# A change to a kernel

A Trainium2 kernel in raw Bass. Each change is traced through the code before it is run; then its result is given, and at the end why.

## The kernel

This version passes the check below.

~~~python
import concourse.bass as bass
from concourse import mybir
from contextlib import ExitStack
BATCH, DIM, TABLES = 512, 128, 26
FIELDS = TABLES + 1
PAIRS = FIELDS * (FIELDS - 1) // 2
HID1, HID2 = 512, 256
P = 128
TILES = BATCH // P
PAD = 32
QUADS = P // PAD
SLOTS = FIELDS - 1
KZ = -(-SLOTS // QUADS)
M1, M2 = HID1 // P, HID2 // P
ONEHOT = [18, 20, 23, 24, 26]
NOH = len(ONEHOT)
OH_ROWS = 1000
KT = 8
PT = OH_ROWS // KT
GROUPS = [[1, 2, 3, 4], [5, 6, 7, 8], [9, 10, 11, 12], [13, 14, 15, 16], [17, 19, 21], [22, 25]]
NG = len(GROUPS)
HALF = NG // 2
GATHERED = [f for group in GROUPS for f in group]
PLACE = {f: n for n, f in enumerate(GATHERED)}
SETS = 4
PER_SET = P // QUADS // SETS
def dlrm_tower(nc, dense, ids, ids_by_table, tables, w1, b1, w2, b2, w3, out):
    fp32, i32, bf16, fp16 = mybir.dt.float32, mybir.dt.int32, mybir.dt.bfloat16, mybir.dt.float16
    ALU, ACT = mybir.AluOpType, mybir.ActivationFunctionType
    ctx = ExitStack()
    with ctx:
        def sb(name, shape, dt=fp32):
            return ctx.enter_context(nc.sbuf_tensor(name, shape, dt))
        def ps(name, shape):
            return ctx.enter_context(nc.psum_tensor(name, shape, fp32))
        def sem(name):
            return ctx.enter_context(nc.semaphore(name))
        ids_sb = sb("ids_sb", [P, TILES, TABLES], i32)
        dense_sb = sb("dense_sb", [P, TILES, DIM])
        rows = [sb(f"rows{i}", [P, len(GATHERED), DIM]) for i in range(2)]
        ident = sb("ident", [P, P])
        xT = sb("xT", [DIM, BATCH])
        CT = sb("CT", [DIM, P, PAD])
        Z = sb("Z", [P, KZ, P])
        w1z = sb("w1z", [P, KZ, HID1])
        w1x = sb("w1x", [P, 2, HID1])
        w1s = sb("w1s", [P, HID1])
        w2_sb = sb("w2_sb", [P, M1, HID2])
        w3_sb = sb("w3_sb", [P, M2])
        b1_sb = sb("b1_sb", [P, M1])
        b2_sb = sb("b2_sb", [P, M2])
        h1 = sb("h1", [P, M1, P])
        h2 = sb("h2", [P, M2, P])
        y = sb("y", [1, BATCH])
        tab = sb("tab", [PT, NOH, KT * DIM])
        rest = sb("rest", [PT, NOH, KT * DIM])
        idw = sb("idw", [P, NOH, BATCH], i32)
        idh = sb("idh", [PT, NOH, BATCH], fp16)
        row_i = sb("row_i", [PT, KT], i32)
        row_f = sb("row_f", [PT, KT])
        onehot = sb("onehot", [PT, NOH, KT, BATCH], bf16)
        found = sb("found", [DIM, NOH, BATCH])
        def halves(t):
            return t[:, :, :].bitcast(bf16).rearrange("p i (n h) -> p i n h", h=2)
        high, middle, low = halves(tab)[:, :, :, 1], halves(rest)[:, :, :, 1], halves(rest)[:, :, :, 0]
        pT = [ps(f"pT{i}", [P, 4, P]) for i in range(2)]
        pS = ps("pS", [P, 6, 4 * P])
        pG = [pS[:, 2 * i:2 * i + 2, :].rearrange("p b (q c) -> p (b q) c", c=P) for i in range(2)]
        pH = [pS[:, 4 + i, :].rearrange("p (m c) -> p m c", c=P) for i in range(2)]
        pY = pH[0][0:1, 3, :]
        ids_in = sem("ids_in")
        idw_in = sem("idw_in")
        tab_in = [sem(f"tab_in{i}") for i in range(NOH)]
        dense_in = sem("dense_in")
        wz_in = sem("wz_in")
        wx_in = sem("wx_in")
        w2_in = sem("w2_in")
        small_in = sem("small_in")
        gathered = [[sem(f"gathered{b}_{i}") for i in range(NG)] for b in range(2)]
        w1z_zero = sem("w1z_zero")
        ct_zero = sem("ct_zero")
        ident_zero = sem("ident_zero")
        ident_ready = sem("ident_ready")
        row_i_ready = sem("row_i_ready")
        row_f_ready = sem("row_f_ready")
        idh_ready = sem("idh_ready")
        onehot_ready = sem("onehot_ready")
        middle_ready = sem("middle_ready")
        low_ready = sem("low_ready")
        found_ps = sem("found_ps")
        found_ready = sem("found_ready")
        w1s_ready = sem("w1s_ready")
        xT_ps = sem("xT_ps")
        xT_ready = sem("xT_ready")
        transposed = sem("transposed")
        ct_fixed = sem("ct_fixed")
        ct_dve = sem("ct_dve")
        ct_act = sem("ct_act")
        gram = sem("gram")
        z_dve = sem("z_dve")
        z_act = sem("z_act")
        h1_ps = sem("h1_ps")
        h1_dve = sem("h1_dve")
        h1_act = sem("h1_act")
        h2_ps = sem("h2_ps")
        h2_dve = sem("h2_dve")
        h2_act = sem("h2_act")
        y_ps = sem("y_ps")
        y_ready = sem("y_ready")
        out_done = sem("out_done")
        SMALL = 3
        block = ctx.enter_context(nc.Block())
        @block.sync
        def _(sp):
            sp.dma_start(ids_sb[:, :, :], ids.rearrange("(t p) f -> p t f", p=P)).then_inc(ids_in, 16)
            for i, f in enumerate(ONEHOT):
                sp.dma_start(idw[:, i, :], ids_by_table[f - 1:f, :].to_broadcast([P, BATCH])).then_inc(idw_in, 16)
                for part in (slice(0, 120), slice(120, PT)):
                    sp.dma_start(tab[part, i, :], tables[f - 1].rearrange("(p k) d -> p (k d)", k=KT)[part, :]
                                 ).then_inc(tab_in[i], 16)
                if i == 0:
                    sp.dma_start(dense_sb[:, :, :], dense.rearrange("(t p) d -> p t d", p=P)).then_inc(dense_in, 16)
            sp.dma_start(w1x[:, 0, :], w1[0:DIM, :]).then_inc(wx_in, 16)
            sp.dma_start(w1x[:, 1, :], w1[DIM + PAIRS:2 * DIM + PAIRS, :]).then_inc(wx_in, 16)
            sp.wait_ge(w1z_zero, 1)
            row = DIM
            for f in range(SLOTS):
                n = SLOTS - f
                p0 = PAD * (f % QUADS) + f + 1
                sp.dma_start(w1z[p0:p0 + n, f // QUADS, :], w1[row:row + n, :]).then_inc(wz_in, 16)
                row += n
            sp.dma_start(w2_sb[:, :, :], w2.rearrange("(m p) n -> p m n", p=P)).then_inc(w2_in, 16)
            with nc.allow_non_contiguous_dma(reason="a few hundred bias and weight words"):
                sp.dma_start(b1_sb[:, :], b1.rearrange("(m p) -> p m", p=P)).then_inc(small_in, 16)
                sp.dma_start(b2_sb[:, :], b2.rearrange("(m p) -> p m", p=P)).then_inc(small_in, 16)
                sp.dma_start(w3_sb[:, :], w3.rearrange("(m p) o -> p (m o)", p=P)).then_inc(small_in, 16)
            sp.wait_ge(y_ready, TILES)
            sp.dma_start(out.rearrange("b o -> o b"), y[:, :]).then_inc(out_done, 16)
            sp.wait_ge(out_done, 16)
        @block.gpsimd
        def _(pool):
            pool.iota(row_i[:, :], [[1, KT]], base=0, channel_multiplier=KT).then_inc(row_i_ready, 1)
            pool.memset(ident[:, :], 0.0).then_inc(ident_zero, 1)
            pool.wait_ge(ident_zero, 1)
            pool.affine_select(out=ident[:, :], in_=ident[:, :], compare_op=ALU.not_equal, fill=1.0,
                               base=0, pattern=[[-1, P]], channel_multiplier=1).then_inc(ident_ready, 1)
            pool.wait_ge(ids_in, 16)
            for t in range(TILES):
                for i in range(NG):
                    if t >= 2:
                        pool.wait_ge(transposed, NG * (t - 2) + i + 1)
                    for f in GROUPS[i]:
                        pool.indirect_dma_start(
                            out=rows[t % 2][:, PLACE[f], :], out_offset=None, in_=tables[f - 1][:, :],
                            in_offset=bass.IndirectOffsetOnAxis(ap=ids_sb[:, t, f - 1:f], axis=0)
                        ).then_inc(gathered[t % 2][i], 16)
        def move_blocks(copy, samples, r, done):
            for s in samples:
                for j in range(QUADS):
                    n = (SLOTS - j + QUADS - 1) // QUADS
                    b = r * PER_SET * QUADS + s
                    src = pG[r % 2][PAD * s:PAD * (s + 1), :, s * SLOTS + j:s * SLOTS + j + QUADS * (n - 1) + 1:QUADS]
                    dst = Z[PAD * j:PAD * (j + 1), 0:n, b:b + QUADS * (PER_SET - 1) + 1:QUADS]
                    last = copy(dst.rearrange("p k q -> p q k"), src)
            last.then_inc(done, 1)
        def evacuate_group(copy, i, done):
            fields = GROUPS[i]
            columns = CT[:, :, fields[0]:fields[-1] + 1:fields[1] - fields[0]]
            copy(columns.rearrange("p b f -> p f b"), pT[i % 2][:, 0:len(fields), :]).then_inc(done, 1)
        @block.tensor
        def _(pe):
            def transposes(t, i):
                pe.wait_ge(gathered[t % 2][i], 16 * len(GROUPS[i]) * (t // 2 + 1))
                before = HALF * t + i // 2
                if before:
                    pe.wait_ge(ct_act if i % 2 else ct_dve, before)
                for n, f in enumerate(GROUPS[i]):
                    last = nc.tensor.transpose(pT[i % 2][:, n, :], rows[t % 2][:, PLACE[f], :], ident[:, :])
                last.then_inc(transposed, 1)
            pe.wait_ge(ident_ready, 1)
            pe.wait_ge(dense_in, 16)
            for t in range(TILES):
                last = nc.tensor.transpose(pT[1][:, t, :], dense_sb[:, t, :], ident[:, :])
            last.then_inc(xT_ps, 1)
            with pe.Fori(0, NOH) as i:
                for part, ready in ((high, onehot_ready), (middle, middle_ready), (low, low_ready)):
                    pe.wait_ge(ready, i + 1)
                    for k in range(KT):
                        last = nc.tensor.matmul(
                            pS[:, bass.ds(i, 1), :].rearrange("p i b -> p (i b)"),
                            part[:, bass.ds(i, 1), k * DIM:(k + 1) * DIM].rearrange("p i d -> p (i d)"),
                            onehot[:, bass.ds(i, 1), k, :].rearrange("p i b -> p (i b)"),
                            start=(part is high and k == 0), stop=(part is low and k == KT - 1))
                last.then_inc(found_ps, 1)
            pe.wait_ge(xT_ready, 1)
            for i in range(NG):
                transposes(0, i)
            for t in range(TILES):
                ahead = [] if t == TILES - 1 else list(range(NG))
                def next_transposes(n):
                    for _ in range(min(n, len(ahead))):
                        transposes(t + 1, ahead.pop(0))
                pe.wait_ge(ct_fixed, t + 1)
                pe.wait_ge(ct_dve, HALF * (t + 1))
                pe.wait_ge(ct_act, HALF * (t + 1))
                if t == 0:
                    pe.wait_ge(found_ready, NOH)
                for r in range(SETS):
                    if r >= 2:
                        pe.wait_ge(z_dve, SETS * t + r - 1)
                        pe.wait_ge(z_act, SETS * t + r - 1)
                    for q in range(PER_SET):
                        four = slice(QUADS * (r * PER_SET + q), QUADS * (r * PER_SET + q + 1))
                        last = nc.tensor.matmul(
                            pG[r % 2][:, q, 0:QUADS * SLOTS].rearrange("p (s f) -> p s f", s=QUADS),
                            CT[:, four, :].rearrange("p s f -> p (s f)"), CT[:, four, 0:SLOTS],
                            start=True, stop=True)
                    last.then_inc(gram, 1)
                next_transposes(2)
                if t == 0:
                    pe.wait_ge(wz_in, 16 * SLOTS)
                    pe.wait_ge(w1s_ready, 1)
                pe.wait_ge(z_dve, SETS * (t + 1))
                pe.wait_ge(z_act, SETS * (t + 1))
                if t >= 1:
                    pe.wait_ge(y_ready, t)
                for m in range(M1):
                    acc, cols = pH[m // 2][:, m % 2, :], slice(m * P, (m + 1) * P)
                    nc.tensor.matmul(acc, w1s[:, cols], xT[:, t * P:(t + 1) * P], start=True, stop=False)
                    for k in range(KZ):
                        used = PAD * min(SLOTS - QUADS * k, QUADS)
                        last = nc.tensor.matmul(acc, w1z[0:used, k, cols], Z[0:used, k, :],
                                                start=False, stop=(k == KZ - 1))
                    if m % 2:
                        last.then_inc(h1_ps, 1)
                next_transposes(2)
                if t == 0:
                    pe.wait_ge(w2_in, 16)
                    pe.wait_ge(small_in, 16 * SMALL)
                pe.wait_ge(h1_dve, t + 1)
                pe.wait_ge(h1_act, t + 1)
                for m in range(M2):
                    for k in range(M1):
                        last = nc.tensor.matmul(pH[m][:, 2, :], w2_sb[:, k, m * P:(m + 1) * P], h1[:, k, :],
                                                start=(k == 0), stop=(k == M1 - 1))
                    last.then_inc(h2_ps, 1)
                next_transposes(1)
                pe.wait_ge(h2_dve, t + 1)
                pe.wait_ge(h2_act, t + 1)
                for k in range(M2):
                    last = nc.tensor.matmul(pY, w3_sb[:, k:k + 1], h2[:, k, :], start=(k == 0), stop=(k == M2 - 1))
                last.then_inc(y_ps, 1)
                next_transposes(1)
        @block.scalar
        def _(act):
            def copy(dst, src):
                return nc.scalar.copy(dst, src)
            def fixed_fields(t):
                cols = bass.ds(t * P, P)
                copy(CT[:, :, 0:1].rearrange("p b f -> p (b f)"), xT[:, cols])
                for i, f in enumerate(ONEHOT):
                    last = copy(CT[:, :, f:f + 1].rearrange("p b f -> p (b f)"), found[:, i, cols])
                last.then_inc(ct_fixed, 1)
            def group(t, i):
                act.wait_ge(transposed, NG * t + i + 1)
                evacuate_group(copy, i, ct_act)
            def blocks(t):
                for r in range(SETS):
                    act.wait_ge(gram, SETS * t + r + 1)
                    move_blocks(copy, (2, 3), r, z_act)
            def hidden1(t):
                act.wait_ge(h1_ps, 2 * (t + 1))
                for m in (2, 3):
                    last = nc.scalar.activation(h1[:, m, :], pH[1][:, m % 2, :], ACT.Relu, bias=b1_sb[:, m:m + 1])
                last.then_inc(h1_act, 1)
            def hidden2(t):
                act.wait_ge(h2_ps, M2 * (t + 1))
                nc.scalar.activation(h2[:, 1, :], pH[1][:, 2, :], ACT.Relu, bias=b2_sb[:, 1:2]).then_inc(h2_act, 1)
            act.wait_ge(idw_in, 16 * NOH)
            for i in range(NOH):
                copy(idh[:, i, :], idw[0:PT, i, :]).then_inc(idh_ready, 1)
            act.wait_ge(xT_ps, 1)
            copy(xT[:, :], pT[1][:, :, :].rearrange("p t b -> p (t b)")).then_inc(xT_ready, 1)
            for i in range(NOH):
                act.wait_ge(found_ps, i + 1)
                copy(found[:, i, :], pS[:, i, :]).then_inc(found_ready, 1)
            act.wait_ge(ct_zero, 1)
            act.wait_ge(xT_ready, 1)
            act.wait_ge(found_ready, NOH)
            fixed_fields(0)
            for i in range(1, NG, 2):
                group(0, i)
            act.wait_ge(small_in, 16 * SMALL)
            with act.Fori(0, TILES - 1) as t:
                blocks(t)
                fixed_fields(t + 1)
                group(t + 1, 1)
                hidden1(t)
                group(t + 1, 3)
                hidden2(t)
                group(t + 1, 5)
            t = TILES - 1
            blocks(t)
            hidden1(t)
            hidden2(t)
        @block.vector
        def _(dve):
            def copy(dst, src):
                return nc.vector.tensor_copy(dst, src)
            def group(t, i):
                dve.wait_ge(transposed, NG * t + i + 1)
                evacuate_group(copy, i, ct_dve)
            def blocks(t):
                for r in range(SETS):
                    dve.wait_ge(gram, SETS * t + r + 1)
                    move_blocks(copy, (0, 1), r, z_dve)
            def hidden1(t):
                dve.wait_ge(h1_ps, 2 * t + 1)
                for m in (0, 1):
                    last = nc.vector.tensor_scalar(h1[:, m, :], pH[0][:, m, :], b1_sb[:, m:m + 1], 0.0,
                                                   ALU.add, ALU.max)
                last.then_inc(h1_dve, 1)
            def hidden2(t):
                dve.wait_ge(h2_ps, M2 * t + 1)
                nc.vector.tensor_scalar(h2[:, 0, :], pH[0][:, 2, :], b2_sb[:, 0:1], 0.0,
                                        ALU.add, ALU.max).then_inc(h2_dve, 1)
            def result(t):
                dve.wait_ge(y_ps, t + 1)
                nc.vector.tensor_copy(y[:, bass.ds(t * P, P)], pY).then_inc(y_ready, 1)
            nc.vector.memset(w1z[:, :, :], 0.0).then_inc(w1z_zero, 1)
            nc.vector.memset(CT[:, :, FIELDS:PAD], 0.0).then_inc(ct_zero, 1)
            dve.wait_ge(row_i_ready, 1)
            copy(row_f[:, :], row_i[:, :]).then_inc(row_f_ready, 1)
            dve.wait_ge(row_f_ready, 1)
            for i in range(NOH):
                dve.wait_ge(idh_ready, i + 1)
                dve.wait_ge(tab_in[i], 32)
                for k in range(KT):
                    last = nc.vector.tensor_scalar(onehot[:, i, k, :], idh[:, i, :], row_f[:, k:k + 1], None,
                                                   ALU.is_equal)
                last.then_inc(onehot_ready, 1)
                nc.vector.tensor_tensor(rest[:, i, :], tab[:, i, :], high[:, i, :], ALU.subtract).then_inc(middle_ready, 1)
                dve.wait_ge(middle_ready, i + 1)
                nc.vector.tensor_tensor(low[:, i, :], rest[:, i, :], middle[:, i, :], ALU.subtract).then_inc(low_ready, 1)
            dve.wait_ge(wx_in, 32)
            nc.vector.tensor_tensor(w1s[:, :], w1x[:, 0, :], w1x[:, 1, :], ALU.add).then_inc(w1s_ready, 1)
            for i in range(0, NG, 2):
                group(0, i)
            dve.wait_ge(small_in, 16 * SMALL)
            with dve.Fori(0, TILES - 1) as t:
                blocks(t)
                group(t + 1, 0)
                hidden1(t)
                group(t + 1, 2)
                hidden2(t)
                group(t + 1, 4)
                result(t)
            t = TILES - 1
            blocks(t)
            hidden1(t)
            hidden2(t)
            result(t)
_INS = (["r_dense_output", "ids", "ids_by_table"] + [f"tbl_{i}" for i in range(TABLES)]
        + ["W_top1", "b_top1", "W_top2", "b_top2", "W_top3"])
def kernel(**inputs):
    import numpy as _np
    import concourse.bacc as _bacc
    from concourse import mybir as _mybir
    from concourse.bass_utils import run_bass_kernel_spmd as _run
    nc = _bacc.Bacc("TRN2", target_bir_lowering=False, num_devices=1)
    arrays, args = {}, []
    inputs["ids_by_table"] = _np.asarray(inputs["ids"]).T
    for name in _INS:
        a = _np.ascontiguousarray(inputs[name])
        arrays[f"in_{name}_dram"] = a
        args.append(nc.dram_tensor(f"in_{name}_dram", a.shape, _mybir.dt.from_np(a.dtype), kind="ExternalInput").ap())
    out = nc.dram_tensor("out_0_dram", (BATCH, 1), _mybir.dt.float32, kind="ExternalOutput").ap()
    dlrm_tower(nc, *args[:3], args[3:3 + TABLES], *args[3 + TABLES:], out)
    r = _run(nc, [arrays], core_ids=[0])
    return r.results[0]["out_0_dram"]
~~~

## The check

Each version is built for the chip and then run in the instruction-level simulator with its race detector on. The run must end, and the outputs must be finite and agree with the reference within bounds. A version can fail by a data race, a semaphore race, a deadlock, NaN or inf, wrong values, a read of memory that it has not written, or a refusal by the build. The simulator fills memory that was never written with NaN and refuses most reads of bytes that still belong to an earlier tile.

## Change 1, to the kernel above

~~~diff
--- before.py
+++ after.py
@@ -9,21 +9,26 @@
 TILES = BATCH // P
 PAD = 32
 QUADS = P // PAD
-SLOTS = FIELDS - 1
-KZ = -(-SLOTS // QUADS)
+SHIFT = FIELDS // 2
+BLOCKS = FIELDS - SHIFT
+KZ = -(-BLOCKS // QUADS)
 M1, M2 = HID1 // P, HID2 // P
-ONEHOT = [18, 20, 23, 24, 26]
+ONEHOT = [13, 18, 20, 23, 24, 26]
 NOH = len(ONEHOT)
 OH_ROWS = 1000
 KT = 8
 PT = OH_ROWS // KT
-GROUPS = [[1, 2, 3, 4], [5, 6, 7, 8], [9, 10, 11, 12], [13, 14, 15, 16], [17, 19, 21], [22, 25]]
+GROUPS = [[1, 2, 3, 4], [5, 6, 7, 8], [9, 10, 11, 12], [14, 15, 16, 17], [19, 21], [22, 25]]
 NG = len(GROUPS)
 HALF = NG // 2
 GATHERED = [f for group in GROUPS for f in group]
 PLACE = {f: n for n, f in enumerate(GATHERED)}
 SETS = 4
 PER_SET = P // QUADS // SETS
+MOVES = 2
+PER_MOVE = P // QUADS // MOVES
+def pair_row(f, g):
+    return DIM + f * (FIELDS - 1) - f * (f - 1) // 2 + g - f - 1
 def dlrm_tower(nc, dense, ids, ids_by_table, tables, w1, b1, w2, b2, w3, out):
     fp32, i32, bf16, fp16 = mybir.dt.float32, mybir.dt.int32, mybir.dt.bfloat16, mybir.dt.float16
     ALU, ACT = mybir.AluOpType, mybir.ActivationFunctionType
@@ -41,6 +46,10 @@
         ident = sb("ident", [P, P])
         xT = sb("xT", [DIM, BATCH])
         CT = sb("CT", [DIM, P, PAD])
+        MG = sb("MG", [P, P // QUADS, BLOCKS])
+        behind = sb("behind", [P, SHIFT], i32)
+        after = sb("after", [P, SHIFT], i32)
+        mask = sb("mask", [P, SHIFT], i32)
         Z = sb("Z", [P, KZ, P])
         w1z = sb("w1z", [P, KZ, HID1])
         w1x = sb("w1x", [P, 2, HID1])
@@ -69,7 +78,7 @@
         pH = [pS[:, 4 + i, :].rearrange("p (m c) -> p m c", c=P) for i in range(2)]
         pY = pH[0][0:1, 3, :]
         ids_in = sem("ids_in")
-        idw_in = sem("idw_in")
+        idw_in = [sem(f"idw_in{i}") for i in range(NOH)]
         tab_in = [sem(f"tab_in{i}") for i in range(NOH)]
         dense_in = sem("dense_in")
         wz_in = sem("wz_in")
@@ -97,6 +106,11 @@
         ct_dve = sem("ct_dve")
         ct_act = sem("ct_act")
         gram = sem("gram")
+        behind_ready = sem("behind_ready")
+        after_ready = sem("after_ready")
+        mask_ready = sem("mask_ready")
+        copied = sem("copied")
+        merged = sem("merged")
         z_dve = sem("z_dve")
         z_act = sem("z_act")
         h1_ps = sem("h1_ps")
@@ -109,12 +123,13 @@
         y_ready = sem("y_ready")
         out_done = sem("out_done")
         SMALL = 3
+        WZ = 2 * SHIFT + sum(KZ - (g + 1) // QUADS for g in range(SHIFT))
         block = ctx.enter_context(nc.Block())
         @block.sync
         def _(sp):
             sp.dma_start(ids_sb[:, :, :], ids.rearrange("(t p) f -> p t f", p=P)).then_inc(ids_in, 16)
             for i, f in enumerate(ONEHOT):
-                sp.dma_start(idw[:, i, :], ids_by_table[f - 1:f, :].to_broadcast([P, BATCH])).then_inc(idw_in, 16)
+                sp.dma_start(idw[:, i, :], ids_by_table[f - 1:f, :].to_broadcast([P, BATCH])).then_inc(idw_in[i], 16)
                 for part in (slice(0, 120), slice(120, PT)):
                     sp.dma_start(tab[part, i, :], tables[f - 1].rearrange("(p k) d -> p (k d)", k=KT)[part, :]
                                  ).then_inc(tab_in[i], 16)
@@ -123,12 +138,21 @@
             sp.dma_start(w1x[:, 0, :], w1[0:DIM, :]).then_inc(wx_in, 16)
             sp.dma_start(w1x[:, 1, :], w1[DIM + PAIRS:2 * DIM + PAIRS, :]).then_inc(wx_in, 16)
             sp.wait_ge(w1z_zero, 1)
-            row = DIM
-            for f in range(SLOTS):
-                n = SLOTS - f
-                p0 = PAD * (f % QUADS) + f + 1
-                sp.dma_start(w1z[p0:p0 + n, f // QUADS, :], w1[row:row + n, :]).then_inc(wz_in, 16)
-                row += n
+            pieces = []
+            for b in range(SHIFT):
+                pieces.append((b, 1, b + 1, SHIFT, pair_row(b, b + 1)))
+                c = b + SHIFT
+                pieces.append((b, 1, c + 1, FIELDS - 1 - c, pair_row(c, c + 1)))
+            for g in range(SHIFT):
+                b = g + 1
+                while b < BLOCKS:
+                    n = min(QUADS - b % QUADS, BLOCKS - b)
+                    pieces.append((b, n, g, 1, pair_row(g, b + SHIFT)))
+                    b += n
+            for b, n, g, m, row in pieces:
+                p0 = PAD * (b % QUADS) + g
+                partitions = slice(p0, p0 + m) if n == 1 else slice(p0, p0 + PAD * (n - 1) + 1, PAD)
+                sp.dma_start(w1z[partitions, b // QUADS, :], w1[row:row + n * m, :]).then_inc(wz_in, 16)
             sp.dma_start(w2_sb[:, :, :], w2.rearrange("(m p) n -> p m n", p=P)).then_inc(w2_in, 16)
             with nc.allow_non_contiguous_dma(reason="a few hundred bias and weight words"):
                 sp.dma_start(b1_sb[:, :], b1.rearrange("(m p) -> p m", p=P)).then_inc(small_in, 16)
@@ -144,6 +168,10 @@
             pool.wait_ge(ident_zero, 1)
             pool.affine_select(out=ident[:, :], in_=ident[:, :], compare_op=ALU.not_equal, fill=1.0,
                                base=0, pattern=[[-1, P]], channel_multiplier=1).then_inc(ident_ready, 1)
+            pool.wait_ge(ident_ready, 1)
+            for s in range(QUADS):
+                last = pool.iota(behind[PAD * s:PAD * (s + 1), :], [[-1, SHIFT]], base=0, channel_multiplier=1)
+            last.then_inc(behind_ready, 1)
             pool.wait_ge(ids_in, 16)
             for t in range(TILES):
                 for i in range(NG):
@@ -154,13 +182,18 @@
                             out=rows[t % 2][:, PLACE[f], :], out_offset=None, in_=tables[f - 1][:, :],
                             in_offset=bass.IndirectOffsetOnAxis(ap=ids_sb[:, t, f - 1:f], axis=0)
                         ).then_inc(gathered[t % 2][i], 16)
-        def move_blocks(copy, samples, r, done):
+        def table_columns(r, s, first, n):
+            return pG[r % 2][PAD * s:PAD * (s + 1), :, s * FIELDS + first:s * FIELDS + first + n]
+        def merged_columns(r, s, n):
+            return MG[PAD * s:PAD * (s + 1), r * PER_SET:(r + 1) * PER_SET, 0:n]
+        def move_merged(copy, samples, part, done):
             for s in samples:
                 for j in range(QUADS):
-                    n = (SLOTS - j + QUADS - 1) // QUADS
-                    b = r * PER_SET * QUADS + s
-                    src = pG[r % 2][PAD * s:PAD * (s + 1), :, s * SLOTS + j:s * SLOTS + j + QUADS * (n - 1) + 1:QUADS]
-                    dst = Z[PAD * j:PAD * (j + 1), 0:n, b:b + QUADS * (PER_SET - 1) + 1:QUADS]
+                    n = (BLOCKS - j + QUADS - 1) // QUADS
+                    q0 = part * PER_MOVE
+                    b = q0 * QUADS + s
+                    src = MG[PAD * s:PAD * (s + 1), q0:q0 + PER_MOVE, j:j + QUADS * (n - 1) + 1:QUADS]
+                    dst = Z[PAD * j:PAD * (j + 1), 0:n, b:b + QUADS * (PER_MOVE - 1) + 1:QUADS]
                     last = copy(dst.rearrange("p k q -> p q k"), src)
             last.then_inc(done, 1)
         def evacuate_group(copy, i, done):
@@ -207,28 +240,27 @@
                     pe.wait_ge(found_ready, NOH)
                 for r in range(SETS):
                     if r >= 2:
-                        pe.wait_ge(z_dve, SETS * t + r - 1)
-                        pe.wait_ge(z_act, SETS * t + r - 1)
+                        pe.wait_ge(merged, SETS * t + r - 1)
                     for q in range(PER_SET):
                         four = slice(QUADS * (r * PER_SET + q), QUADS * (r * PER_SET + q + 1))
                         last = nc.tensor.matmul(
-                            pG[r % 2][:, q, 0:QUADS * SLOTS].rearrange("p (s f) -> p s f", s=QUADS),
-                            CT[:, four, :].rearrange("p s f -> p (s f)"), CT[:, four, 0:SLOTS],
+                            pG[r % 2][:, q, 0:QUADS * FIELDS].rearrange("p (s f) -> p s f", s=QUADS),
+                            CT[:, four, :].rearrange("p s f -> p (s f)"), CT[:, four, 0:FIELDS],
                             start=True, stop=True)
                     last.then_inc(gram, 1)
-                next_transposes(2)
+                next_transposes(4)
                 if t == 0:
-                    pe.wait_ge(wz_in, 16 * SLOTS)
+                    pe.wait_ge(wz_in, 16 * WZ)
                     pe.wait_ge(w1s_ready, 1)
-                pe.wait_ge(z_dve, SETS * (t + 1))
-                pe.wait_ge(z_act, SETS * (t + 1))
+                pe.wait_ge(z_dve, MOVES * (t + 1))
+                pe.wait_ge(z_act, MOVES * (t + 1))
                 if t >= 1:
                     pe.wait_ge(y_ready, t)
                 for m in range(M1):
                     acc, cols = pH[m // 2][:, m % 2, :], slice(m * P, (m + 1) * P)
                     nc.tensor.matmul(acc, w1s[:, cols], xT[:, t * P:(t + 1) * P], start=True, stop=False)
                     for k in range(KZ):
-                        used = PAD * min(SLOTS - QUADS * k, QUADS)
+                        used = PAD * min(BLOCKS - QUADS * k, QUADS)
                         last = nc.tensor.matmul(acc, w1z[0:used, k, cols], Z[0:used, k, :],
                                                 start=False, stop=(k == KZ - 1))
                     if m % 2:
@@ -244,13 +276,11 @@
                         last = nc.tensor.matmul(pH[m][:, 2, :], w2_sb[:, k, m * P:(m + 1) * P], h1[:, k, :],
                                                 start=(k == 0), stop=(k == M1 - 1))
                     last.then_inc(h2_ps, 1)
-                next_transposes(1)
                 pe.wait_ge(h2_dve, t + 1)
                 pe.wait_ge(h2_act, t + 1)
                 for k in range(M2):
                     last = nc.tensor.matmul(pY, w3_sb[:, k:k + 1], h2[:, k, :], start=(k == 0), stop=(k == M2 - 1))
                 last.then_inc(y_ps, 1)
-                next_transposes(1)
         @block.scalar
         def _(act):
             def copy(dst, src):
@@ -267,7 +297,12 @@
             def blocks(t):
                 for r in range(SETS):
                     act.wait_ge(gram, SETS * t + r + 1)
-                    move_blocks(copy, (2, 3), r, z_act)
+                    for s in range(QUADS):
+                        last = copy(merged_columns(r, s, BLOCKS), table_columns(r, s, SHIFT, BLOCKS))
+                    last.then_inc(copied, 1)
+                    if (r + 1) % (SETS // MOVES) == 0:
+                        act.wait_ge(merged, SETS * t + r + 1)
+                        move_merged(copy, (2, 3), r // (SETS // MOVES), z_act)
             def hidden1(t):
                 act.wait_ge(h1_ps, 2 * (t + 1))
                 for m in (2, 3):
@@ -276,8 +311,8 @@
             def hidden2(t):
                 act.wait_ge(h2_ps, M2 * (t + 1))
                 nc.scalar.activation(h2[:, 1, :], pH[1][:, 2, :], ACT.Relu, bias=b2_sb[:, 1:2]).then_inc(h2_act, 1)
-            act.wait_ge(idw_in, 16 * NOH)
             for i in range(NOH):
+                act.wait_ge(idw_in[i], 16)
                 copy(idh[:, i, :], idw[0:PT, i, :]).then_inc(idh_ready, 1)
             act.wait_ge(xT_ps, 1)
             copy(xT[:, :], pT[1][:, :, :].rearrange("p t b -> p (t b)")).then_inc(xT_ready, 1)
@@ -295,10 +330,10 @@
                 blocks(t)
                 fixed_fields(t + 1)
                 group(t + 1, 1)
+                group(t + 1, 3)
                 hidden1(t)
-                group(t + 1, 3)
+                group(t + 1, 5)
                 hidden2(t)
-                group(t + 1, 5)
             t = TILES - 1
             blocks(t)
             hidden1(t)
@@ -312,8 +347,16 @@
                 evacuate_group(copy, i, ct_dve)
             def blocks(t):
                 for r in range(SETS):
-                    dve.wait_ge(gram, SETS * t + r + 1)
-                    move_blocks(copy, (0, 1), r, z_dve)
+                    dve.wait_ge(mask_ready, 1)
+                    dve.wait_ge(copied, SETS * t + r + 1)
+                    for s in range(QUADS):
+                        out_cols = merged_columns(r, s, SHIFT)
+                        keep = mask[PAD * s:PAD * (s + 1), None, :].to_broadcast(list(out_cols.shape))
+                        last = nc.vector.copy_predicated(out_cols, keep, table_columns(r, s, 0, SHIFT))
+                    last.then_inc(merged, 1)
+                    if (r + 1) % (SETS // MOVES) == 0:
+                        dve.wait_ge(merged, SETS * t + r + 1)
+                        move_merged(copy, (0, 1), r // (SETS // MOVES), z_dve)
             def hidden1(t):
                 dve.wait_ge(h1_ps, 2 * t + 1)
                 for m in (0, 1):
@@ -332,6 +375,11 @@
             dve.wait_ge(row_i_ready, 1)
             copy(row_f[:, :], row_i[:, :]).then_inc(row_f_ready, 1)
             dve.wait_ge(row_f_ready, 1)
+            dve.wait_ge(behind_ready, 1)
+            nc.vector.tensor_scalar(after[:, :], behind[:, :], 1, None, ALU.is_ge).then_inc(after_ready, 1)
+            dve.wait_ge(after_ready, 1)
+            nc.vector.scalar_tensor_tensor(mask[:, :], behind[:, :], SHIFT, after[:, :],
+                                           ALU.is_le, ALU.mult).then_inc(mask_ready, 1)
             for i in range(NOH):
                 dve.wait_ge(idh_ready, i + 1)
                 dve.wait_ge(tab_in[i], 32)
@@ -347,19 +395,16 @@
             for i in range(0, NG, 2):
                 group(0, i)
             dve.wait_ge(small_in, 16 * SMALL)
-            with dve.Fori(0, TILES - 1) as t:
+            for t in range(TILES):
                 blocks(t)
-                group(t + 1, 0)
+                if t < TILES - 1:
+                    group(t + 1, 0)
+                    group(t + 1, 2)
                 hidden1(t)
-                group(t + 1, 2)
+                if t < TILES - 1:
+                    group(t + 1, 4)
                 hidden2(t)
-                group(t + 1, 4)
                 result(t)
-            t = TILES - 1
-            blocks(t)
-            hidden1(t)
-            hidden2(t)
-            result(t)
 _INS = (["r_dense_output", "ids", "ids_by_table"] + [f"tbl_{i}" for i in range(TABLES)]
         + ["W_top1", "b_top1", "W_top2", "b_top2", "W_top3"])
 def kernel(**inputs):
~~~

### Trace

1. Hunks in order.
 - Constants: SHIFT = 13, BLOCKS = 14, KZ = 4. ONEHOT gains 13, so NOH = 6. GROUPS is regrouped with 20 gathered fields. MOVES = 2, PER_MOVE = 16, plus `pair_row`.
 - Buffers: MG, `behind`, `after`, `mask`. Semaphores: one `idw_in` per table, `behind_ready`, `after_ready`, `mask_ready`, `copied`, `merged`.
 - SP: `w1z` is loaded in `pieces`, counted by WZ.
 - Pool: four iotas into `behind`.
 - `move_blocks` becomes `table_columns`, `merged_columns` and `move_merged`.
 - PE: gram width 4*27, waits on `merged` and on MOVES, transposes split 4 + 2.
 - ACT: copies to MG, then moves; groups reordered.
 - DVE: `copy_predicated`, then moves; mask built; loop unrolled.

2. Fields. The onehot fields {13,18,20,23,24,26}, groups 1-12, 14-17, {19,21}, {22,25} and field 0 make 27, each once. Each group is an arithmetic progression: `19:22:2` gives 19, 21 and `22:26:3` gives 22, 25. Table 13 must have 1000 rows for `(p k)` with part 120:125; the table shapes are not printed, so this stays unseen.

3. SBUF space per partition. rows 20480, CT 16384, tab + rest 49152, onehot 49152, idw 12288, idh 6144, found 12288, w1z 8192, Z 2048, MG 1792, masks 156, and the remainder about 20.5 KB. The sum is 198556 bytes. The Trainium skill's SBUF page gives about 208 KiB usable (212992), so some 14 KB is free.

4. PSUM with NOH = 6. `pS` has 6 banks, so i = 5 lands in bank 5, which is pH[1]. Could h1 overwrite it before ACT reads? PE waits `found_ready, NOH` = 6 before the first gram, hence before any pH write. PE on bank i and ACT on bank i-1 are different banks. Closed.

5. Gram. Columns s*27+g end at 108, within 128. A set has 8 q over two banks. `CT[:, four, 0:FIELDS]` has shape [128,4,27]; output rearranged s=4 matches. All 27 columns are written by `ct_fixed`, `ct_dve`, `ct_act`, and columns 27-31 are zeroed by the memset that ACT awaits through `ct_zero` before `ct_fixed`.

6. Merge values. ACT writes MG[f,b] = G[f,b+13], b = 0..13. `behind` = f-b; `after` is f-b >= 1; `mask` is that times f-b <= 13. DVE then puts G[f,b] where b < f <= b+13, b = 0..12. Each quadrant has its own iota with base 0, so f must count from the operand's first partition; the pages do not state it, and the form of the code relies on it.

7. Weights. Piece one, b: partitions b+1..b+13, rows pair (b,b+1) on: the mask region exactly. Piece two, c = b+13: partitions c+1..26 hold G[f,c]. For b = 12, c = 25, one row. Piece three: partition g < b holds G[g,b+13], pair (g,b+13). Diagonal f = b keeps zero weight, and its pair (b,b+13) is in piece one. The count 169 + 91 + 91 = 351 = PAIRS. `pair_row(1,2)` = 128+26 = 154, as the old running row gives.

8. WZ. Piece-three chunks per g: 4-(g+1)//4, giving 12+12+8+2 = 34, plus 26 = 60 DMAs, all awaited at 960. Destinations are disjoint. The strided one, g = 0, b = 4, n = 4, has partitions 0,32,64,96 of k = 1: the last is 96+g, in range. Is a partition step of 32 legal? The one-row rule concerns compute engines; the DMA page only demands that partitions come from dim 0, which they do. `w1z_zero` orders the memset.

9. `move_merged`. n = 4,4,3,3 for j = 0..3. src columns j = 1: 1,5,9,13 of 14. dst columns for part 1, s = 3: 67..127 by 4, 16 of them. Shapes [32,16,n] agree. h1 reads k = 3 with used = 64, blocks 12 and 13, j = 0 and 1, which were written. No unwritten Z is read.

10. Ordering around MG. ACT copies after `gram` 4t+r+1, then increments `copied`; DVE reads after `copied`, so PE's writes are ordered transitively. Both move engines wait `merged` >= 4t+2 (r = 1) or 4t+4 (r = 3). Could ACT's copy at t+1 overwrite MG while DVE still moves? It needs `gram` 4(t+1)+1, whose matmul follows PE's `z_dve, MOVES * (t + 1)` and the `z_act` wait. Ordered.

11. pG reuse. r = 2 waits `merged` 4t+1, implying ACT's and DVE's reads of set 0 ended. r = 0 of t+1 follows both z waits, which follow `merged` 4t+4. ACT on set r+1 and DVE on set r use different bank pairs, so no bank collision. Z overwritten at t+1 lies behind gram t+1, after the h1 matmuls of t, and matmuls complete in order.

12. The removed DVE `gram` wait. CT evacuation by DVE for t+1 needs gram t finished; `copied` 4t+4 comes after ACT's `gram` 4t+4, so the order survives.

13. Deadlock. PE t = 0: transposes (1,0),(1,1) need counts 3, already met. (1,2) needs `ct_dve` 4, from DVE group(1,0) after blocks(0), whose grams are all issued. (1,3) needs `ct_act` 4 likewise. After h1, (1,4),(1,5) need 5, given by group(1,2) and group(1,3), which precede hidden1. h2 then proceeds; group 4 and group 5 come before hidden2 and their transposes are already issued. 4 + 2 empties `ahead`. The last trip has none, and DVE's `if t < TILES - 1` matches. No cycle.

14. Operand legality. `copy_predicated` has an SBUF mask and PSUM data, all starting at 32s, so one PSUM input and no quadrant clash. The mask is int32, 0 or 1. Argument order and accepted mask dtype are not printed. `behind_ready` rides only the last iota; each core is FIFO and completion joins all eight, so the earlier ones are covered. DVE waits `after_ready` and `mask_ready` on its own writes.

15. Semaphores. `idw_in[i]` gets one DMA of 16; `copied` is raised only by ACT, `merged` only by DVE. Distinct counts, no mixed increments.

16. Weighing. No fault was found in values, order or space. The riskiest new access is DVE's predicated read of pG and write to MG, closed by `dve.wait_ge(copied, SETS * t + r + 1)` and by PE's `merged` wait. The residue is builder acceptance of the predicated copy and strided-partition DMA. A pass is forecast.

Verdict before the run: it passes the check (chance of passing: 77 in 100).

### Result

The version passed the check.

## Why change 1 passed

A near version failed with a data race:

~~~text
RaceCondition: Serialization hazard (Pool instruction with Q7 core 2 writing SBUF partitions 32-47 then Pool instruction with Q7 core 0 writing SBUF partitions 32-47): the earlier instruction is Pool instruction #8 and engine Pool is only synchronized with Pool instructions through #7 when the current instruction issues; two Q7 cores both reading, or both writing, the same 16 SBUF partitions at the same time can corrupt data and hang the Pool engine (seen on trn2 hardware). Make the Pool engine wait for the earlier instruction's completion before it issues the current one.
Earlier instruction:
[cut]
~~~

From that version to this one:

~~~diff
--- before.py
+++ after.py
@@ -169,4 +169,5 @@
             pool.affine_select(out=ident[:, :], in_=ident[:, :], compare_op=ALU.not_equal, fill=1.0,
                                base=0, pattern=[[-1, P]], channel_multiplier=1).then_inc(ident_ready, 1)
+            pool.wait_ge(ident_ready, 1)
             for s in range(QUADS):
                 last = pool.iota(behind[PAD * s:PAD * (s + 1), :], [[-1, SHIFT]], base=0, channel_multiplier=1)
~~~

The easiest place to break was Pool's step from `affine_select` to the new iotas. `affine_select` writes all 128 partitions of `ident`, so Q7 core 2 holds partitions 32-47. Cores are counted from the operand's start partition, so the iota with s = 1, writing `behind[PAD * s:PAD * (s + 1), :]` from partition 32, puts core 0 on partitions 32-47. The buffers differ, but the message's rule concerns two cores writing the same 16 partitions, not the same bytes.

`pool.wait_ge(ident_ready, 1)` closes this: the increment rides on `affine_select`, and the GPSIMD page states that consecutive Pool instructions are no barrier between cores.

The near version lacks only that line. Its message names core 2, then core 0, on partitions 32-47, with the earlier instruction #8 and synchronization only through #7. The details are cut, but the added line awaits only `affine_select`, and only the s = 1 iota puts core 0 on partitions 32-47, so these two are the pair.

The four iotas need no wait among themselves: all four use cores 0 and 1, each on 32 partitions of its own. The order of MG and Z and the reuse of pG hold by `gram`, `copied`, `merged`, `z_dve` and `z_act`, as the trace followed.

The trace in hindsight. The forecast was right, but the deciding line was not tested. Step 1 lists "Pool: four iotas into `behind`" and omits the added `pool.wait_ge(ident_ready, 1)`; step 14 orders the iotas only towards DVE. The neighbour `affine_select` was never compared by core and partition. Steps 10, 11 and 13 did close the MG, pG and transpose orders.

One statement is false: step 7 puts the pair (b,b+13) of every diagonal f = b in piece one, but for b = 13 the pair (13,26) lies in piece two, with c = 13; it is still loaded once. Recounted: 198556 bytes, 351 pairs, 60 weight DMAs, 960.

Guesses: step 2 rested on unseen table shapes, step 6 on each iota counting from its operand's first partition, step 14 on the unprinted operand rules of `copy_predicated`. The pass settles these for the builder and simulator, along with the strided-partition DMA of step 8; on the chip, not run.

To carry over. When Pool compute instructions with different start partitions are added after another Pool instruction, map each one's cores from its own start partition, and look for a completion wait wherever two different cores write the same 16 partitions, even in different buffers.
